# A change to a kernel

A Trainium2 kernel in raw Bass. Each change is traced through the code before it is run; then its result is given, and at the end why.

## The kernel

This version passes the check below. Parts that the changes do not touch are left out, as marked.

~~~python
import numpy as np
import concourse.bass as bass
import concourse.mybir as mybir
from concourse.alu_op_type import AluOpType as ALU
F32 = mybir.dt.float32
BF16 = mybir.dt.bfloat16
I32 = mybir.dt.int32
ACT = mybir.ActivationFunctionType
X = mybir.AxisListType.X
P = 128
B, L, D = 2, 1024, 128
T = B * L
NT = T // P
NTB = L // P
BLK = 512
NB = T // BLK
TPB = BLK // P
class Arena:
    def __init__(self, nc, words):
        self.t, self.words, self.top = nc.alloc_sbuf_tensor("arena", [P, words], F32), words, 0
    def reset(self):
        self.top = 0
    def take(self, shape, dtype=F32):
# ... lines 24 to 34 left out
class Count:
    def __init__(self, nc, name):
        self.sem, self.n = nc.alloc_semaphore(name), 0
    def on(self, instruction, by=1):
        instruction.then_inc(self.sem, by)
        self.n += by
        return self.n
class Core:
    def __init__(self, nc):
        self.nc, self.mem, self.named = nc, {}, {}
        self.pe, self.dve, self.act, self.pool, self.sp = nc.tensor, nc.vector, nc.scalar, nc.gpsimd, nc.sync
        self.own_dve, self.own_act, self.own_pool = (Count(nc, "own_" + n) for n in ("dve", "act", "pool"))
        self.loads = Count(nc, "loads")
        self.psum = nc.alloc_psum_tensor("psum", [P, 8, BLK], F32)
        self.turn = 0
# ... lines 50 to 60 left out
    def keep(self, name, shape, dtype=F32):
        self.mem[name] = self.nc.alloc_sbuf_tensor(name, shape, dtype)
    def sb(self, name, shape, dtype=F32):
        self.mem[name] = self.arena.take(shape, dtype)
        return self.mem[name]
    def load(self, name, source, shape, dtype=F32):
        self.loads.on(self.sp.dma_start(self.sb(name, shape, dtype)[:], source), 16)
# ... lines 68 to 70 left out
def norm_dve(c, x, eps, landed):
    dve, own, k = c.dve, c.own_dve, c.turn
    bn, mv, rs, xn = c.mem["bn"], c.mem["mv"], c.mem["rs"], c.mem["xn"]
# ... lines 74 to 87 left out
def norm_pe(c, banks):
    pe, ps, k, xn, ident = c.pe, c.psum, c.turn, c.mem["xn"], c.mem["ident"]
# ... lines 90 to 92 left out
            pe.wait_ge(c.sem("n_xnt"), NB * k + b - len(banks) + 1)
# ... lines 94 to 97 left out
    act, ps, k, rs = c.act, c.psum, c.turn, c.mem["rs"]
# ... lines 99 to 102 left out
        act.copy(out_at(b), ps[:, banks[b % len(banks)], :]).then_inc(c.sem("n_xnt"), 1)
# ... lines 104 to 109 left out
def logits_pe(c, name, weights):
    pe, ps, xnT, lt, S = c.pe, c.psum, c.mem["xnT"], c.mem["lt"], c.sem
    for b, bank in enumerate((0, 1, 3, 4)):
# ... lines 113 to 117 left out
        mm = pe.transpose(ps[:, 2, t * NE:(t + 1) * NE], lt[:, t // TPB, t % TPB * P:(t % TPB + 1) * P], c.mem["ident"][0:NE, 0:NE])
    mm.then_inc(S(name + "_lgt"), 1)
def logits_dve(c, name):
    for b, bank in enumerate((0, 1, 3, 4)):
        c.dve.wait_ge(c.sem(name + "_lg"), b + 1)
        c.dve.tensor_copy(c.mem["lt"][:, b, :], c.psum[0:NE, bank, :]).then_inc(c.sem(name + "_lt"), 1)
def route_pe(c, name, top):
    pe, ps, s, S = c.pe, c.psum, c.mem, c.sem
# ... lines 126 to 131 left out
    step = 2 * TPB
# ... lines 133 to 141 left out
def route_dve(c, name, bias, top):
    s, dve, own, ps, S = c.mem, c.dve, c.own_dve, c.psum, c.sem
# ... lines 144 to 147 left out
        dve.tensor_copy(s["values"][:, 0:2, k * NT:(k + 1) * NT], s["number"][:])
# ... lines 149 to 166 left out
    before, total = ps[:, 3, 0:NT * NE], ps[:, 4, 0:NT * NE]
# ... lines 168 to 180 left out
    step = 1
    while step <= NT:
        dve_step(c, dve.tensor_tensor(b[:, NT:2 * NT + 1, :], a[:, NT:2 * NT + 1, :],
                                      a[:, NT - step:2 * NT + 1 - step, :], ALU.add))
        a, b, step = b, a, 2 * step
    count = a[:, 2 * NT, :].unsqueeze(2).broadcast_to([P, NE, NT])
    more, tiles, begin, end, below = (s[n] for n in ("more", "tiles", "begin", "end", "below"))
    dve_step(c, dve.tensor_tensor(more[:], count, s["mult"][:].unsqueeze(1).broadcast_to([P, NE, NT]), ALU.is_gt))
# ... lines 189 to 206 left out
    n, TC, values = tiles_of(top), top * NT, s["values"]
    flat = lambda v: v.rearrange("p k t -> p (k t)")
    if top == 2:
        dve.wait_ge(S(name + "_gexp"), 1)
        g, rest = s["g"], s["rest"]
        part = lambda c0: values[:, c0, :].rearrange("p (k t) -> p k t", k=top)
# ... lines 213 to 221 left out
    step = 2 * TPB
# ... lines 223 to 231 left out
    after, owner, expert = s["after"], s["owner"], s["expert"]
# ... lines 233 to 263 left out
        self.t, self.pair, self.slot, self.turn = s - lag, (k - lag) % 2, (k - lag) % SLOTS, turn + (k - lag) // SLOTS
# ... lines 265 to 267 left out
def experts_pe(c, name, top, gated):
    pe, ps, m, S = c.pe, c.psum, c.mem, c.sem
    n, ident, wup, wdown = tiles_of(top), m["ident"], m["e_up"], m["e_down"]
# ... lines 271 to 281 left out
    def step(turn, k):
        x0, u, g, d = (Lag(turn, k, lag, n) for lag in range(4))
        if u.there:
            e = expert_of(c, pe, u.t)
            pe.wait_ge(copied, u.t + 1)
            pe.sem_inc(S("unread"), 1)
            pe.matmul(ps[:, u.pair, :], xt[:, u.pair, :], merged(wup[:, bass.ds(e, 1), 0:F]), start=True, stop=True).then_inc(up, 1)
        if not gated and x0.there:
            turn_x(turn, k)
        if d.there:
            ed = bass.ds(expert_of(c, pe, d.t), 1) if gated else slice(0, 1)
            pe.wait_ge(ready, d.t + 1)
            pe.wait_ge(hcopied, d.t + 1)
            pe.sem_inc(S("unread"), 1)
            for f in range(FC):
                mm = pe.matmul(ps[:, 5 + 2 * d.pair, 0:P], ht[:, f * P:(f + 1) * P], merged(wdown[:, ed, f * P:(f + 1) * P]),
                               start=f == 0, stop=f == FC - 1)
            mm.then_inc(down, 1)
        if g.there:
            pe.wait_ge(hidden, g.t + 1)
            for f in range(FC):
                mm = pe.transpose(ps[:, 4, f * P:(f + 1) * P], h[:, g.pair, f * P:(f + 1) * P], ident[:])
            mm.then_inc(hturned, 1)
        if gated and x0.there:
            turn_x(turn, k)
        if gated and u.there:
            pe.matmul(ps[:, 2 + u.pair, :], xt[:, u.pair, :], merged(wup[:, bass.ds(e, 1), F:2 * F]),
                      start=True, stop=True).then_inc(again, 1)
    steps(pe, n, step)
def experts_dve(c, name, top, gated):
    dve, ps, m, S = c.dve, c.psum, c.mem, c.sem
# ... lines 313 to 327 left out
    def step(turn, k):
        x0, u, g, d = (Lag(turn, k, lag, n) for lag in range(4))
        if not gated and u.there:
            e = expert_of(c, dve, u.t)
            dve.wait_ge(up, u.t + 1)
            dve.sem_inc(S("unread"), 1)
            dve.tensor_tensor(sg[:, u.pair, :], ps[:, u.pair, :], merged(m["e_bias"][:, bass.ds(e, 1), :]), ALU.add).then_inc(hidden, 1)
        if not gated and x0.there:
            turn_x(turn, k, x0)
        if d.there:
            if d.begun:
                dve.wait_ge(stored[d.slot], 16 * d.turn)
                dve.sem_inc(S("unread"), 1)
            dve.tensor_copy(m["e_to"][:, d.slot:d.slot + 1], m["target"][:, bass.ds(d.t, 1)]).then_inc(aimed, 1)
            dve.wait_ge(down, d.t + 1)
            yp = ps[:, 5 + 2 * d.pair, 0:P]
            if gated:
                dve.tensor_scalar(y[:, d.slot, :], yp, m["gate"][:, bass.ds(d.t, 1)], None, ALU.mult).then_inc(ready, 1)
            else:
                dve.tensor_copy(y[:, d.slot, :], yp).then_inc(ready, 1)
        if gated and x0.there:
            turn_x(turn, k, x0)
        if gated and u.there:
            dve.wait_ge(again, u.t + 1)
            dve.wait_ge(acted, u.t + 1)
            dve.tensor_tensor(h[:, u.pair, :], sg[:, u.pair, :], ps[:, 2 + u.pair, :], ALU.mult).then_inc(hidden, 1)
# ... lines 354 to 356 left out
def experts_act(c, name, top, gated):
    act, ps, m, S = c.act, c.psum, c.mem, c.sem
# ... lines 359 to 361 left out
    def step(turn, k):
        u, g = Lag(turn, k, 1, n), Lag(turn, k, 2, n)
        if u.there and gated:
            act.wait_ge(up, u.t + 1)
            act.activation(sg[:, u.pair, :], ps[:, u.pair, :], ACT.Silu).then_inc(acted, 1)
        if u.there and not gated:
            act.wait_ge(hidden, u.t + 1)
            act.activation(h[:, u.pair, :], sg[:, u.pair, :], ACT.Gelu).then_inc(acted, 1)
        if g.there:
            act.wait_ge(hturned, g.t + 1)
            act.copy(ht[:], ps[:, 4, :]).then_inc(hcopied, 1)
    steps(act, n, step)
def experts_pool(c, name, top, gated, src, dst):
    pool, m, S = c.pool, c.mem, c.sem
# ... lines 376 to 379 left out
    add = dict(compute_op=ALU.add) if gated else {}
# ... lines 381 to 386 left out
        pool.sem_inc(S("unread"), 1)
        index = bass.IndirectOffsetOnAxis(ap=m["e_from"][:, k:k + 1], axis=0)
        pool.indirect_dma_start(xs[:, k, :], None, src, index).then_inc(landed[k], 16)
    def scatter(turn, k, d):
# ... lines 391 to 394 left out
        pool.sem_inc(S("unread"), 1)
        pool.wait_ge(ready, d.t + 3)
        pool.sem_inc(S("unread"), 1)
        index = bass.IndirectOffsetOnAxis(ap=m["e_to"][:, d.slot:d.slot + 1], axis=0)
        pool.indirect_dma_start(dst, index, y[:, d.slot, :], None, **add).then_inc(stored[d.slot], 16)
    def step(turn, k):
        x0, d = Lag(turn, k, 0, n), Lag(turn, k, 3, n)
        if not gated and x0.there and x0.more:
            gather(x0.t + SLOTS, k)
        if d.there:
            scatter(turn, k, d)
        if gated and x0.there and x0.more:
            gather(x0.t + SLOTS, k)
# ... lines 408 to 410 left out
def results_sp(c, name, top, rows):
    for k in range(SLOTS):
        c.sp.wait_ge(c.sem(f"{name}_stored{k}"), 16 * (tiles_of(top) // SLOTS))
    for n in range(NB):
        at = slice(n * TPB, (n + 1) * TPB)
        c.sp.dma_start(c.mem["e_back"][:, at, :],
                       rows[n * BLK:(n + 1) * BLK].rearrange("(t p) d -> p t d", p=P)).then_inc(c.sem(f"{name}_back{n}"), 16)
def sorted_memory(c, w, top, up):
    n = tiles_of(top)
    for name, shape in (("lower", [P, NE * NE]), ("mult", [P, NT]), ("lanes", [P, P])):
# ... lines 421 to 426 left out
    for name, shape in (("lo", [P, NT, NE]), ("rank", [P, NT, NE]),
                        ("first", [P, NT, NE]), ("second", [P, NT, NE]), ("sel", [P, NT, NE]), ("pick", [P, NT, NE]),
                        ("l1", [P, NT]), ("l2", [P, NT]), ("g1", [P, NT]), ("g2", [P, NT]), ("ones", [P, P]),
                        ("scan0", [P, 2 * NT + 1, NE]), ("scan1", [P, 2 * NT + 1, NE]), ("more", [P, NE, NT]),
                        ("tiles", [P, NE]), ("begin", [P, NE]), ("end", [P, NE]), ("below", [P, NE, NE]),
                        ("row", [P, NT, NE]), ("pick2", [P, top, NT, NE]), ("rowf", [P, top, NT]),
# ... lines 433 to 439 left out
    for name, shape in (("cmp", [P, NT, NE, NE]), ("eq", [P, NT, NE, NE]), ("lower_b", [P, NE * NE]), ("at_lane", [P, top * NT, P]), ("at_tile", [P, top * NT, n]), ("carry", [P, top * NT, C, n]),
                        ("values", [P, C, top * NT]), ("lanes_b", [P, P]), ("tiles_b", [P, n]), ("lane_b", [P, top, NT]),
                        ("tile_b", [P, top, NT])):
        c.sb(name, shape, BF16)
    for name, shape in (("rest", [P, 2, top, NT]), ("found", [P, C, n])):
# ... lines 445 to 462 left out
def rows_out_sp(c, name, k):
    c.sp.wait_ge(c.sem("n_row"), NT * (c.turn + 1))
    c.sp.dma_start(c.rows_x[k].rearrange("(t p) d -> p t d", p=P), c.mem["xn"][:]).then_inc(c.sem(name + "_rows"), 16)
# ... lines 466 to 471 left out
def ffn0_dve(c, x):
    dve, own = c.dve, c.own_dve
    norm_dve(c, x, 1e-5, None)
    dve.wait_ge(c.loads.sem, c.loads.n)
# ... lines 476 to 478 left out
    for n in range(NB):
        dve.wait_ge(c.sem(f"f0_back{n}"), 16)
        xb = x[:, n * TPB:(n + 1) * TPB, :]
        own.on(dve.tensor_tensor(xb, xb, c.mem["e_back"][:, n * TPB:(n + 1) * TPB, :], ALU.add))
def ffn0_pe(c):
    norm_pe(c, (6, 7))
    c.pe.wait_ge(c.loads.sem, c.loads.n)
# ... lines 486 to 506 left out
def ffn1_sp(c, w, x, out):
    for name in ("up", "down", "bias"):
        source = w["f1_" + name]
        c.sp.dma_start(c.mem["e_" + name][:], source.partition_broadcast(P) if name == "bias" else source).then_inc(c.sem("f1_weights"), 16)
# ... lines 511 to 517 left out
def ffn1_dve(c, x):
    m, dve, own, S = c.mem, c.dve, c.own_dve, c.sem
    bc = lambda v, k: m[v][:].unsqueeze(1).broadcast_to([P, k, D])
    norm_dve(c, x, 1e-5, None)
    dve.wait_ge(c.loads.sem, c.loads.n)
# ... lines 523 to 543 left out
    for n in range(NB):
        at = slice(n * TPB, (n + 1) * TPB)
        dve.wait_ge(S("f1_scaled"), n + 1)
        dve_step(c, dve.tensor_tensor(back[:, at, :], back[:, at, :], bc("f1_gamma", TPB), ALU.mult))
        dve.tensor_tensor(x[:, at, :], x[:, at, :], back[:, at, :], ALU.add).then_inc(S("f1_done"), 1)
def ffn1_act(c):
    m, act, S = c.mem, c.act, c.sem
    y, back, rs, off = m["xn"], m["e_back"], m["rs"], m["f1_off"]
# ... lines 552 to 556 left out
    for t in range(NT):
        z = act.activation(back[:, t, :], y[:, t, :], ACT.Identity, scale=rs[:, t:t + 1], bias=off[:, t:t + 1])
        if t % TPB == TPB - 1:
            z.then_inc(S("f1_scaled"), 1)
def ffn1_pe(c):
    norm_pe(c, (6, 7))
    c.pe.wait_ge(c.loads.sem, c.loads.n)
    logits_pe(c, "f1", c.mem["f1_rw"][:])
    route_pe(c, "f1", 1)
    experts_pe(c, "f1", 1, False)
def ffn1(c, w, x, out):
    ffn1_sp(c, w, x, out)
    ffn1_dve(c, x)
    ffn1_pe(c)
    ffn1_act(c)
    experts_pool(c, "f1", 1, False, c.rows_x[1], c.rows_y[1])
def ffn1_layout(a, out):
    out["f1_rw"] = a["L1_ffn_Wr"].T
    out["f1_up"] = a["L1_ffn_W1"].transpose(1, 0, 2)
    out["f1_bias"] = a["L1_ffn_b1"]
    out["f1_down"] = a["L1_ffn_Wo"].reshape(FC, P, D).transpose(1, 0, 2).reshape(P, 1, F)
    out["f1_bo"], out["f1_gamma"], out["f1_beta"] = a["L1_ffn_bo"], a["L1_ffn_gamma"], a["L1_ffn_beta"]
# ... lines 579 to 589 stand in the diff
    c.load("a1_bcol", w["a1_bcol"], [D, 4])
    c.load("a1_bv", w["a1_bv"].partition_broadcast(P), [P, D])
# ... lines 592 to 734 stand in the diff
                                 m["a1_sin"][:, lpos:lpos + BLK], ALU.add, ALU.mult).then_inc(S("a1_tt"), 1)
        dve.wait_ge(S("a1_tt"), n + 1)
# ... lines 737 to 783 stand in the diff
            sums[:, :, :, 0:HD], m["a1_rd"][:, k].unsqueeze(3).broadcast_to([P, NTB, HG, HD]),
            ALU.mult).then_inc(S("a1_at"), 1)
    dve.wait_ge(S("a1_biased"), 1)
# ... lines 787 to 920 stand in the diff
    attn1_act(c)
    attn1_dve(c, x)
    attn1_pool(c, x)
def attn1_layout(a, out):
    swap = np.arange(D).reshape(-1, 2)[:, ::-1].reshape(-1)
    for n in ("q", "k"):
        out[f"a1_w{n}"] = a[f"L1_attn_W{n}"].T
        out[f"a1_w{n}s"] = a[f"L1_attn_W{n}"][swap].T
    out["a1_wv"] = a["L1_attn_Wv"].T
    out["a1_wo"] = a["L1_attn_Wo"].T
    bq, bk = a["L1_attn_bq"], a["L1_attn_bk"]
    out["a1_bcol"] = np.stack([bq, bq[swap], bk, bk[swap]], 1)
    out["a1_bv"], out["a1_bo"] = a["L1_attn_bv"], a["L1_attn_bo"]
    f = np.float32
    inv = (f(1.0) / f(10000.0) ** (np.arange(0, HD, 2, dtype=f) / f(HD))).astype(f)
    ang = np.repeat(np.arange(L, dtype=f)[:, None] * inv[None, :], 2, axis=1).T
    sign = np.where(np.arange(HD) % 2 == 0, f(-1), f(1))[:, None]
    out["a1_cos"] = np.tile(np.cos(ang), (NH, 1)).astype(f)
    out["a1_sin"] = np.tile(np.sin(ang) * sign, (NH, 1)).astype(f)
H0, DK = 4, 32
CH = 32
NCH = L // CH
# ... lines 943 to 948 left out
BS, BU, BO = (slice(k * CH, (k + 1) * CH) for k in range(3))
FIRS = ((1, 0, 1), (2, 1, 2), (3, 3, 8))
UNITS = ((5,), (1, 2), (3, 0))
HEADS = [slice(32 * h, 32 * h + 32) for h in range(H0)]
def attn0_memory(c, w):
    for n, shape in (("w3", [D, 3, D]), ("bw", [D, D]), ("w1x", [D, D]), ("w1s", [P, D]), ("w2", [D, 24]),
                     ("b1", [D, 1]), ("tapc", [D, 2, 4]), ("ow", [D, D]), ("onorm", [D, 1]), ("fw1", [D, 1]), ("fw", [P, 44]),
# ... lines 956 to 1010 left out
def attn0_sp(c, scr_a, scr_t):
    sp, m, S = c.sp, c.mem, c.sem
# ... lines 1013 to 1015 left out
    for j in range(4):
        for g in range(H0):
            sp.dma_start(v4[32 * j:32 * j + 32, g, :, PAD + j:PAD + L],
                         br[32 * g:32 * g + 32, 5, :].rearrange("p (b t) -> p b t", b=B)[:, :, 0:L - j]).then_inc(S("a0_v4"), 16)
# ... lines 1020 to 1032 left out
def attn0_pool(c):
    pool, m, S = c.pool, c.mem, c.sem
    v4, kk, op, br, tmp = m["v4"], m["kk"], m["op"], m["br"], m["tmp"]
    pool.memset(op[:, NCH], 0.0).then_inc(S("a0_opz"), 1)
    pool.wait_ge(c.loads.sem, c.loads.n)
# ... lines 1038 to 1040 left out
    for b in range(B):
        pool.tensor_copy(op[:, 0:NCH, b, QT, :],
                         kk[:, 0, b * L:(b + 1) * L].rearrange("p (n i) -> p n i", i=CH)).then_inc(S("a0_qtok"), 1)
# ... lines 1044 to 1057 left out
def attn0_dve(c, x):
    dve, own, ps, m, S = c.dve, c.own_dve, c.psum, c.mem, c.sem
    bt, tt, op, br, kk, am, xnd, asub = (m[n] for n in ("bt", "tt", "op", "br", "kk", "am", "xnd", "asub"))
    z2, csum, sbuf, st, uh = (m[n] for n in ("z2", "csum", "sbuf", "st", "uh"))
# ... lines 1062 to 1067 left out
    dve.wait_ge(c.loads.sem, c.loads.n)
    dve.tensor_tensor(m["a0_wf"][:], m["a0_w3"][:, 0, :].unsqueeze(1).broadcast_to([D, 4, D]),
                      m["taps"], ALU.mult).then_inc(S("a0_wf"), 1)
    for n in range(NB):
# ... lines 1072 to 1075 left out
        for j in range(4):
            for s in range(2):
                tap, src, dst = m["a0_tapc"][:, s, j:j + 1], z2[:, s, b, t0 + j:t0 + j + BLK], csum[:, n % 2, s, :]
                if j == 0:
                    dve.tensor_scalar(dst, src, tap, None, ALU.mult).then_inc(S("a0_conv"), 1)
                else:
                    dve.wait_ge(S("a0_conv"), 8 * n + 2 * j + s - 1)
                    dve.scalar_tensor_tensor(dst, src, tap, dst, ALU.mult, ALU.add).then_inc(S("a0_conv"), 1)
    dve.wait_ge(S("a0_conv_out"), NB)
    dve_step(c, dve.tensor_scalar(bt[:], bt[:], 0.5, 0.5, ALU.mult, ALU.add))
    dve.tensor_tensor(m["a0_wfir"][:], m["a0_fw"][:].unsqueeze(2).broadcast_to([P, 44, 32]),
                      m["a0_diag"][:].unsqueeze(1).broadcast_to([P, 44, 32]), ALU.mult).then_inc(S("a0_wfir"), 1)
    own.on(dve.tensor_tensor(xnd, br[:, 5, :], bt[:], ALU.mult))
    for n in range(2 * NB):
        s, sl = key_query(n)
        dve.wait_ge(S("a0_rn"), n + 1)
        dve.tensor_tensor(kk[:, s, sl], kk[:, s, sl], ps[:, n, :], ALU.mult).then_inc(S("a0_qk"), 1)
# ... lines 1093 to 1097 left out
    for b in range(B):
        for g in range(GR):
# ... lines 1100 to 1104 left out
            dve.tensor_tensor(op[:, 4 * g:4 * g + 4, b, AT, :], prods[:, :, 0, :],
                              m["a0_incl"][:].unsqueeze(1).broadcast_to([P, 4, CH]), ALU.mult).then_inc(S("a0_am"), 1)
# ... lines 1107 to 1146 left out
    raw, stt, sqb, fu, part, tmp, lo, mh, wexp = (m[n] for n in ("raw", "stt", "sqb", "fu", "part", "tmp", "a0_lo", "a0_m", "wexp"))
# ... lines 1148 to 1182 left out
    for n in range(NB):
        sl, t = block_sl(n), tmp[:, n % 2]
        for s in range(S6):
            k = n * S6 + s
            dve.wait_ge(S("a0_wt"), k + 1)
            to = fu[:, sl] if s == 0 else t[:, s - 1, :]
# ... lines 1189 to 1205 left out
    for n in range(NB):
        dve.wait_ge(S("a0_out"), n + 1)
        xb = x[:, n * TPB:(n + 1) * TPB, :]
        own.on(dve.tensor_tensor(xb, xb, ps[:, n, :].rearrange("p (t d) -> p t d", d=D), ALU.add))
def attn0_act(c):
    act, own, ps, m, S = c.act, c.own_act, c.psum, c.mem, c.sem
    xp, z2, csum, kk, bt, br, sq, kbuf, ab = (m[n] for n in ("xp", "z2", "csum", "kk", "bt", "br", "sq", "kbuf", "ab"))
    norm_act(c, (6, 7), lambda b: xp[:, b // 2, 3 + b % 2 * BLK:3 + b % 2 * BLK + BLK])
    act.wait_ge(c.loads.sem, c.loads.n)
    for n in range(NB):
        b, t0, sl, base = n // 2, n % 2 * BLK, block_sl(n), 4 * (n % 2)
# ... lines 1217 to 1255 left out
        for i, (s, _, _) in enumerate(FIRS):
# ... lines 1257 to 1273 left out
    act.activation(g0, g0, ACT.Ln, bias=1.0).then_inc(S("a0_softplus"), 1)
# ... lines 1275 to 1287 left out
            act.sem_inc(S("unread"), 1)
# ... lines 1289 to 1333 left out
def attn0_pe(c):
    pe, ps, m, S = c.pe, c.psum, c.mem, c.sem
    xp, kk, br, sq, ab, kbuf, v4 = (m[n] for n in ("xp", "kk", "br", "sq", "ab", "kbuf", "v4"))
# ... lines 1337 to 1340 left out
    for n in range(NB):
        b, t0, base = n // 2, n % 2 * BLK, 4 * (n % 2)
# ... lines 1343 to 1379 left out
        for i, (_, g0, ng) in enumerate(FIRS):
# ... lines 1381 to 1392 left out
    sbuf, st, uh, op = m["sbuf"], m["st"], m["uh"], m["op"]
# ... lines 1394 to 1396 left out
            pe.sem_inc(S("unread"), 1)
# ... lines 1398 to 1421 left out
            pe.sem_inc(S("unread"), 1)
            for b in range(B):
                pe.wait_ge(S("a0_sc"), n * B + b + 1)
                pe.sem_inc(S("unread"), 1)
# ... lines 1426 to 1432 left out
                pe.sem_inc(S("unread"), 1)
# ... lines 1434 to 1441 left out
                pe.sem_inc(S("unread"), 1)
# ... lines 1443 to 1547 left out
    for n, shape in (("x", [P, NT, D]), ("xn", [P, NT, D]), ("xnT", [P, T + 8]), ("bn", [P, NT, 6]),
                     ("mv", [P, NT, 2]), ("rs", [P, NT]), ("ident", [P, P]), ("zero", [P, D])):
        c.keep(n, shape)
    c.sp.dma_start(c.mem["ident"][:], w["ident"]).then_inc(c.sem("ident"), 16)
# ... lines 1552 to 1566 left out
    c.pe.wait_ge(c.sem("ident"), 16)
# ... lines 1568 to 1571 left out
    c.turn = 1
# ... lines 1573 to 1577 left out
    c.turn = 2
# ... lines 1579 to 1583 left out
    c.turn = 3
# ... lines 1585 to 1598 left out
~~~

## The check

Each version is built for the chip and then run in the instruction-level simulator with its race detector on. The run must end, and the outputs must be finite and agree with the reference within bounds. A version can fail by a data race, a semaphore race, a deadlock, NaN or inf, wrong values, a read of memory that it has not written, or a refusal by the build. The simulator fills memory that was never written with NaN and refuses most reads of bytes that still belong to an earlier tile.

## Change 1, to the kernel above

~~~diff
--- before.py
+++ after.py
@@ -579,11 +579,17 @@
 NH, HD = 16, 8
 NG = 4
 HG = NH // NG
-KR = 9 * HD
+PAIRS = 7
+KR = PAIRS * HD
 KA = KR + 3
+S1B = 64
 QH = L // BLK
 U = 2 * NTB
 G = B * NG
+TILES = 2 * U
+AHEAD = 26
+UNITS1 = ((1, 0), (1, 1), (0, 0), (0, 1), (1, 2), (1, 3), (0, 2), (0, 3))
+FAST = 4
 def attn1_memory(c, w):
     for n in ("wq", "wqs", "wk", "wks", "wv", "wo"):
         c.load("a1_" + n, w["a1_" + n], [D, D])
@@ -592,143 +598,150 @@
     c.load("a1_bo", w["a1_bo"].partition_broadcast(P), [P, D])
     c.load("a1_cos", w["a1_cos"], [D, L])
     c.load("a1_sin", w["a1_sin"], [D, L])
-    c.sb("a1_t", [P, 2, 2, BLK])
-    c.sb("a1_part", [P, 2, 3, BLK], BF16)
+    c.sb("a1_part", [P, 4, 3, BLK], BF16)
     c.sb("a1_v", [P, NT, D])
     c.sb("a1_q", [P, NG, HG, L], BF16)
     c.sb("a1_k", [P, NG, HG, L], BF16)
     c.sb("a1_va", [P, NTB, NH, 32])
     c.sb("a1_p", [P, 2 * HG, BLK])
     c.sb("a1_o", [P, B * NG * QH, BLK])
+    c.mem["a1_t"] = c.mem["a1_o"][:, 8:16, :].rearrange("p (n k) t -> p n k t", k=2)
     c.sb("a1_mx", [P, 2, HG * 4])
-    c.sb("a1_mr", [P, HG * 4])
+    c.sb("a1_mn", [P, 2, HG * 4])
     c.sb("a1_ms", [P, 3, 32], BF16)
     c.sb("a1_mt", [P, 3, 32], BF16)
     c.sb("a1_rd", [P, 2, NTB, HG])
-def prime_order(project, project_v, max_tile, max_rows):
-    for b in range(QH):
-        project(2 * b)
-        project(2 * b + 1)
-        project_v(b)
-    project(4)
-    project(5)
-    project_v(2)
-    project(6)
-    for t in range(32):
-        if t == 4:
-            project(7)
-        if t == 8:
-            project_v(3)
-        max_tile(t)
-        if t % 16 == 15:
-            max_rows(t // 16)
-def nothing(*_):
-    return None
+def tile_at(n):
+    return n // 32, n % 32 // 16, n % 16 // 4, n % 4
+def banks_of(n):
+    return ((0, 1), (2, 7))[n % 2]
+def tiles_before(u):
+    return [n for n in (2 * u + AHEAD, 2 * u + AHEAD + 1) if n < TILES]
 def attn1_pe(c):
     pe, ps, m, S = c.pe, c.psum, c.mem, c.sem
     xnT, q, kk, va, pt, o = m["xnT"], m["a1_q"], m["a1_k"], m["a1_va"], m["a1_p"], m["a1_o"]
     norm_pe(c, (4, 5))
     pe.wait_ge(c.loads.sem, c.loads.n)
-    pe.sem_inc(S("a1_pv"), U + 2)
     def project(n):
-        b, what = divmod(n, 2)
+        what, b = UNITS1[n]
         pe.wait_ge(S("n_xnt"), NB * c.turn + b + 1)
         if n >= 2:
             pe.wait_ge(S("a1_tt"), n - 1)
-        if b >= 1:
-            pe.wait_ge(S("a1_v"), b)
         xs = xnT[:, b * BLK:(b + 1) * BLK]
         w1, w2 = (("a1_wq", "a1_wqs"), ("a1_wk", "a1_wks"))[what]
-        bank1, bank2 = ((0, 1), (2, 7))[what]
+        bank1, bank2 = banks_of(n)
         pe.matmul(ps[:, bank1, :], m[w1][:], xs, start=True, stop=True)
         pe.matmul(ps[:, bank2, :], m[w2][:], xs, start=True, stop=True).then_inc(S("a1_proj"), 1)
     def project_v(b):
-        pe.wait_ge(S("a1_tt"), 2 * b + 1)
+        pe.wait_ge(S("n_xnt"), NB * c.turn + NB)
         for j in range(TPB):
-            mm = pe.matmul(ps[:, 0, j * D:(j + 1) * D], xnT[:, (b * TPB + j) * P:(b * TPB + j + 1) * P],
+            mm = pe.matmul(ps[:, 3 + b, j * D:(j + 1) * D], xnT[:, (b * TPB + j) * P:(b * TPB + j + 1) * P],
                            m["a1_wv"][:], start=True, stop=True)
         mm.then_inc(S("a1_vp"), 1)
-    def max_tile(st, k, t):
-        qh, h, qt = t // 16, (t % 16) // 4, t % 4
-        bank = 3 + 2 * (t % 2)
-        pe.wait_ge(S("a1_red"), st * 32 + t + 1)
-        for half in range(2):
-            mm = pe.matmul(ps[:, bank + half, :], q[0:KR, k, h, (qh * 4 + qt) * P:(qh * 4 + qt + 1) * P],
-                           kk[0:KR, k, h, half * BLK:(half + 1) * BLK], start=True, stop=True)
-        mm.then_inc(S("a1_s1"), 1)
-    def first_tile(t):
-        if t == 0:
-            pe.wait_ge(S("a1_ones_v"), 1)
-            pe.wait_ge(S("a1_load0"), 32)
-        max_tile(0, 0, t)
-    prime_order(project, project_v, first_tile, nothing)
-    pe.wait_ge(S("a1_v"), NB)
-    pe.wait_ge(S("a1_tt"), 2 * NB)
-    def step(st, k, i, kn):
-        pe.wait_ge(S("a1_va"), st + 1)
-        pe.wait_ge(S(f"a1_load{kn}"), 32 * (i + (2 if kn == 0 else 1)))
-        for u in range(U + 1):
-            qh, kb = divmod(u, NTB)
-            if u < U:
-                if kb == 0:
-                    pe.wait_ge(S(f"a1_mrow{qh}"), 16 * (st + 2))
-                for h in range(HG):
-                    n = u * HG + h
-                    pe.wait_ge(S("a1_exp"), st * (U * HG) + (n + 2 if n else n + 4))
-                    pe.matmul(ps[:, n % 3, :], kk[0:KA, k, h, kb * P:(kb + 1) * P],
-                              q[0:KA, k, h, qh * BLK:(qh + 1) * BLK], start=True, stop=True).then_inc(S("a1_s2"), 1)
-                    if h % 2 == 1:
-                        max_tile(st + 1, kn, 2 * u + h // 2)
-            if u >= 1:
-                uu = u - 1
-                qh1, kb1 = divmod(uu, NTB)
-                pe.wait_ge(S("a1_exp"), st * (U * HG) + (uu * HG + HG + 4))
-                if kb1 == 0:
-                    pe.wait_ge(S("a1_o"), st * QH + qh1 + 1)
-                for h in range(HG):
-                    mm = pe.matmul(ps[32 * h:32 * h + 32, 7, :], va[:, kb1, k * HG + h, :],
-                                   pt[:, (uu % 2) * HG + h, :], start=kb1 == 0, stop=kb1 == NTB - 1,
-                                   skip_group_check=True)
-                mm.then_inc(S("a1_pv"), 1)
-    with pe.Fori(0, B) as i:
-        for k in range(NG):
-            step(i * NG + k, k, i, (k + 1) % NG)
-    pe.wait_ge(S("a1_o"), G * QH + 1)
-    pe.wait_ge(S("a1_red"), (G + 1) * 32 + 2)
-    pe.wait_ge(S("a1_exp"), G * U * HG + 4)
-    for n in range(G):
+    def max_half(n, half):
+        g, qh, h, qt = tile_at(n)
+        k, bank = g % NG, 3 + 2 * (n % 2)
+        if half == 0:
+            if n == 0:
+                pe.wait_ge(S("a1_v"), NB)
+                pe.wait_ge(S("a1_first"), 3 * 16)
+            if n == 16:
+                pe.wait_ge(S("a1_second"), 16)
+            if n >= 32 and n % 32 == 0:
+                pe.wait_ge(S(f"a1_one{g}"), 2 * 16)
+            if n >= 2:
+                pe.wait_ge(S("a1_red"), n - 1)
+        rows = slice(S1B, S1B + KR)
+        mm = pe.matmul(ps[:, bank + half, :], q[rows, k, h, (qh * 4 + qt) * P:(qh * 4 + qt + 1) * P],
+                       kk[rows, k, h, half * BLK:(half + 1) * BLK], start=True, stop=True)
+        if half == 1:
+            mm.then_inc(S("a1_s1"), 1)
+    def scores(u, h):
+        st, qh, kb = u // U, u % U // NTB, u % NTB
+        k, n = st % NG, u * HG + h
+        if h == 0 and u % U == 0:
+            pe.wait_ge(S(f"a1_two{st}"), 2 * 16)
+        if h == 0 and kb == 0:
+            pe.wait_ge(S(f"a1_mrow{qh}"), 16 * (st + 1))
+        if n >= 3:
+            pe.wait_ge(S("a1_exp"), n - 2)
+        pe.matmul(ps[:, n % 3, :], kk[0:KA, k, h, kb * P:(kb + 1) * P],
+                  q[0:KA, k, h, qh * BLK:(qh + 1) * BLK], start=True, stop=True).then_inc(S("a1_s2"), 1)
+    def values(u):
+        st, qh, kb = u // U, u % U // NTB, u % NTB
+        if kb == 0:
+            pe.wait_ge(S("a1_va"), min(st + 1, NG) if st < NG else st + 1)
+            if u >= NTB:
+                pe.wait_ge(S("a1_o"), u // NTB)
+        pe.wait_ge(S("a1_exp"), u * HG + HG)
+        for h in range(HG):
+            mm = pe.matmul(ps[32 * h:32 * h + 32, 7, :], va[:, kb, (st % NG) * HG + h, :],
+                           pt[:, (u % 2) * HG + h, :], start=kb == 0, stop=kb == NTB - 1, skip_group_check=True)
+        mm.then_inc(S("a1_pv"), 1)
+    def out_turned(n):
         k = n % 2
         if n >= 2:
             pe.wait_ge(S("a1_at"), n - 1)
+        pe.wait_ge(S("a1_red"), TILES)
+        pe.wait_ge(S("a1_o"), QH * (n + 1))
         for j in range(NTB):
-            mm = pe.transpose(ps[:, 2 * k + j // TPB, j % TPB * P:(j % TPB + 1) * P],
+            mm = pe.transpose(ps[:, 3 + 2 * k + j // TPB, j % TPB * P:(j % TPB + 1) * P],
                               o[:, n * QH + j // TPB, j % TPB * P:(j % TPB + 1) * P], m["ident"][:])
         mm.then_inc(S("a1_ot"), 1)
+    project(0)
+    project(1)
+    for b in range(NB):
+        project_v(b)
+    project(2)
+    project(3)
+    project(4)
+    project(5)
+    for n in range(AHEAD):
+        max_half(n, 0)
+        max_half(n, 1)
+        if n == 8:
+            project(6)
+        if n == 12:
+            project(7)
+    pe.wait_ge(S("a1_tt"), 8)
+    for u in range(G * U):
+        beside = tiles_before(u)
+        for i, n in enumerate(beside or (None, None)):
+            scores(u, 2 * i)
+            if n is not None:
+                max_half(n, 0)
+            scores(u, 2 * i + 1)
+            if n is not None:
+                max_half(n, 1)
+            if i == 0 and u:
+                values(u - 1)
+        if not beside and u >= G * U - G + 1:
+            out_turned(u - (G * U - G + 1))
+    values(G * U - 1)
+    out_turned(G - 1)
     for b in range(NB):
         pe.wait_ge(S("a1_at"), (b // QH + 1) * NG)
         for j in range(TPB):
-            mm = pe.transpose(ps[:, 4 + b, j * P:(j + 1) * P], m["xn"][:, b * TPB + j, :], m["ident"][:])
+            mm = pe.transpose(ps[:, b % 3, j * P:(j + 1) * P], m["xn"][:, b * TPB + j, :], m["ident"][:])
         mm.then_inc(S("a1_att"), 1)
-    pe.wait_ge(S("a1_at"), G)
+        if b == 2:
+            pe.wait_ge(S("a1_ct"), 1)
     for b in range(NB):
         pe.wait_ge(S("a1_ct"), b + 1)
         for j in range(TPB):
-            mm = pe.matmul(ps[:, b, j * D:(j + 1) * D], xnT[:, (b * TPB + j) * P:(b * TPB + j + 1) * P],
+            mm = pe.matmul(ps[:, 3 + b, j * D:(j + 1) * D], xnT[:, (b * TPB + j) * P:(b * TPB + j + 1) * P],
                            m["a1_wo"][:], start=True, stop=True)
         mm.then_inc(S("a1_out"), 1)
 def attn1_dve(c, x):
     dve, own, ps, m, S = c.dve, c.own_dve, c.psum, c.mem, c.sem
-    v, mx, mr, msp, mt = m["a1_v"], m["a1_mx"], m["a1_mr"], m["a1_ms"], m["a1_mt"]
+    v, mx, msp, mt, part = m["a1_v"], m["a1_mx"], m["a1_ms"], m["a1_mt"], m["a1_part"]
     norm_dve(c, x, 1e-5, None)
     dve.wait_ge(c.loads.sem, c.loads.n)
-    dve.sem_inc(S("a1_red"), 2)
     def project(n):
-        b, what = divmod(n, 2)
-        lpos, b1, t = (b * BLK) % L, 2 * what, m["a1_t"][:, what]
-        bank1, bank2 = ((0, 1), (2, 7))[what]
+        what, b = UNITS1[n]
+        lpos, b1, t = (b * BLK) % L, 2 * what, m["a1_t"][:, n]
+        bank1, bank2 = banks_of(n)
         dve.wait_ge(S("a1_proj"), n + 1)
-        if n >= 2:
-            dve.wait_ge(S("a1_r2"), n - 1)
         own.on(dve.scalar_tensor_tensor(t[:, 0, :], ps[:, bank1, :], m["a1_bcol"][:, b1:b1 + 1],
                                         m["a1_cos"][:, lpos:lpos + BLK], ALU.add, ALU.mult))
         dve.scalar_tensor_tensor(t[:, 1, :], ps[:, bank2, :], m["a1_bcol"][:, b1 + 1:b1 + 2],
@@ -737,47 +750,43 @@
         dve.tensor_tensor(t[:, 0, :], t[:, 0, :], t[:, 1, :], ALU.add).then_inc(S("a1_r0"), 1)
     def project_v(b):
         dve.wait_ge(S("a1_vp"), b + 1)
-        dve.tensor_tensor(v[:, b * TPB:(b + 1) * TPB, :], ps[:, 0, :].rearrange("p (t d) -> p t d", d=D),
+        dve.tensor_tensor(v[:, b * TPB:(b + 1) * TPB, :], ps[:, 3 + b, :].rearrange("p (t d) -> p t d", d=D),
                           m["a1_bv"][:].unsqueeze(1).broadcast_to([P, TPB, D]), ALU.add).then_inc(S("a1_v"), 1)
-    def max_tile(st, t):
-        qh, h, qt = t // 16, (t % 16) // 4, t % 4
-        bank = 3 + 2 * (t % 2)
-        dve.wait_ge(S("a1_s1"), st * 32 + t + 1)
+    def max_tile(n):
+        g, qh, h, qt = tile_at(n)
+        bank, e = 3 + 2 * (n % 2), 2 * g + qh
+        if n % 16 == 0 and e >= 2:
+            dve.wait_ge(S("a1_mn"), e - 1)
+        dve.wait_ge(S("a1_s1"), n + 1)
         dve.tensor_reduce(mx[:, qh, h * 4 + qt:h * 4 + qt + 1],
                           ps[:, bank:bank + 2, :].rearrange("p a b -> p (a b)"), X, ALU.max).then_inc(S("a1_red"), 1)
-    def max_rows(st, qh):
-        e = st * 2 + qh
-        n = HG * 4
-        dve.wait_ge(S("a1_red"), st * 32 + 16 * qh + 18)
-        dve.tensor_scalar(msp[:, 0, 0:n], mx[:, qh, :], -1.0, None, ALU.mult).then_inc(S("a1_chain"), 1)
-        dve.wait_ge(S("a1_chain"), e * 4 + 1)
-        dve.scalar_tensor_tensor(mr[:], mx[:, qh, :], -1.0, msp[:, 0, 0:n], ALU.mult, ALU.subtract).then_inc(S("a1_chain"), 1)
-        dve.wait_ge(S("a1_chain"), e * 4 + 2)
-        dve.tensor_copy(msp[:, 1, 0:n], mr[:]).then_inc(S("a1_chain"), 1)
-        dve.wait_ge(S("a1_chain"), e * 4 + 3)
-        dve.tensor_tensor(msp[:, 2, 0:n], mr[:], msp[:, 1, 0:n], ALU.subtract).then_inc(S("a1_chain"), 1)
-        dve.wait_ge(S("a1_chain"), e * 4 + 4)
-        dve.wait_ge(S("a1_ms"), 64 * (e + 1))
+    def max_rows(e):
+        dve.wait_ge(S("a1_split"), e + 1)
+        if e:
+            dve.wait_ge(S("a1_ms"), 64 * e)
         dve.transpose(mt[:].rearrange("p a b -> p (a b)"), msp[:].rearrange("p a b -> p (a b)")).then_inc(S("a1_mc"), 1)
-    def first_tile(t):
-        if t == 0:
-            dve.wait_ge(S("a1_idle"), 1)
-        max_tile(0, t)
-    prime_order(project, project_v, first_tile, lambda qh: max_rows(0, qh))
-    with dve.Fori(0, B) as i:
-        for k in range(NG):
-            st = i * NG + k
-            for u in range(U):
-                if u == NTB:
-                    max_rows(st + 1, 0)
-                for half in range(2):
-                    max_tile(st + 1, 2 * u + half)
-            max_rows(st + 1, 1)
-    dve.wait_ge(S("a1_red"), (G + 1) * 32 + 2)
+    project(0)
+    project(1)
+    project_v(0)
+    project_v(1)
+    project(2)
+    t, p2 = m["a1_t"][:, 2], part[:, 2]
+    dve.wait_ge(S("a1_h0"), 3)
+    dve.tensor_tensor(t[:, 1, :], t[:, 0, :], p2[:, 0, :], ALU.subtract).then_inc(S("a1_r1q"), 1)
+    project_v(2)
+    dve.wait_ge(S("a1_h1"), 3)
+    dve.tensor_tensor(p2[:, 2, :], t[:, 1, :], p2[:, 1, :], ALU.subtract).then_inc(S("a1_r2q"), 1)
+    project(3)
+    project_v(3)
+    for n in range(TILES):
+        max_tile(n)
+        if n >= 19 and (n - 19) % 16 == 0:
+            max_rows((n - 19) // 16)
+    max_rows(2 * G - 1)
     for n in range(G):
         b, g, k = n // NG, n % NG, n % 2
         dve.wait_ge(S("a1_ot"), n + 1)
-        sums = ps[:, 2 * k:2 * k + 2, :].rearrange("p a b -> p (a b)").rearrange("p (t h d) -> p t h d", t=NTB, d=32)
+        sums = ps[:, 3 + 2 * k:5 + 2 * k, :].rearrange("p a b -> p (a b)").rearrange("p (t h d) -> p t h d", t=NTB, d=32)
         dve_step(c, dve.reciprocal(m["a1_rd"][:, k], sums[:, :, :, HD]))
         dve.tensor_tensor(
             m["xn"][:, b * NTB:(b + 1) * NTB, g * 32:(g + 1) * 32].rearrange("p t (h d) -> p t h d", d=HD),
@@ -787,134 +796,210 @@
     for b in range(NB):
         dve.wait_ge(S("a1_out"), b + 1)
         xb = x[:, b * TPB:(b + 1) * TPB, :]
-        own.on(dve.tensor_tensor(xb, xb, ps[:, b, :].rearrange("p (t d) -> p t d", d=D), ALU.add))
+        own.on(dve.tensor_tensor(xb, xb, ps[:, 3 + b, :].rearrange("p (t d) -> p t d", d=D), ALU.add))
 def attn1_act(c):
     act, ps, m, S = c.act, c.psum, c.mem, c.sem
     pt, o = m["a1_p"], m["a1_o"]
     norm_act(c, (4, 5), xnt_block(c))
     act.wait_ge(c.loads.sem, c.loads.n)
-    act.sem_inc(S("a1_exp"), 4)
-    act.sem_inc(S("a1_o"), 1)
-    def project(n):
-        b, what = divmod(n, 2)
-        t, part = m["a1_t"][:, what], m["a1_part"][:, what]
+    def leading(n):
+        if n >= 4:
+            act.wait_ge(S(f"a1_st{n - 4}"), 48)
         act.wait_ge(S("a1_r0"), n + 1)
-        if n >= 2:
-            act.wait_ge(S(f"a1_st{2 * ((b - 1) // 2) + what}"), 48 * ((b - 1) % 2 + 1))
-        act.copy(part[:, 0, :], t[:, 0, :]).then_inc(S("a1_h0"), 1)
-        act.wait_ge(S("a1_r1"), n + 1)
-        act.copy(part[:, 1, :], t[:, 1, :]).then_inc(S("a1_h1"), 1)
-    prime_order(project, nothing, nothing, nothing)
-    with act.Fori(0, B) as i:
-        for k in range(NG):
-            st = i * NG + k
-            for u in range(U + 1):
-                if u < U:
-                    for h in range(HG):
-                        n = u * HG + h
-                        act.wait_ge(S("a1_s2"), st * (U * HG) + n + 1)
-                        if h == 0:
-                            act.wait_ge(S("a1_pv"), st * U + u + U + 1)
-                        act.activation(pt[:, (u % 2) * HG + h, :], ps[:, n % 3, :], ACT.Exp,
-                                       scale=float(HD) ** -0.5).then_inc(S("a1_exp"), 1)
-                uu = u - 1
-                if u >= 1 and uu % NTB == NTB - 1:
-                    act.wait_ge(S("a1_pv"), st * U + uu + U + 3)
-                    act.sem_inc(S("unread"), 1)
-                    act.copy(o[:, bass.ds(i * (NG * QH) + (k * QH + uu // NTB), 1), :].rearrange("p o q -> p (o q)"),
-                             ps[:, 7, :]).then_inc(S("a1_o"), 1)
+        act.copy(m["a1_part"][:, n % 4, 0, :], m["a1_t"][:, n % 4, 0, :]).then_inc(S("a1_h0"), 1)
+    def following(n):
+        if n == 2:
+            act.wait_ge(S("a1_r1q"), 1)
+        else:
+            act.wait_ge(S("a1_r1"), n + 1 if n < 2 else n)
+        act.copy(m["a1_part"][:, n % 4, 1, :], m["a1_t"][:, n % 4, 1, :]).then_inc(S("a1_h1"), 1)
+    def biased(n):
+        what, b = UNITS1[n]
+        act.wait_ge(S("a1_proj"), n + 1)
+        act.wait_ge(S("a1_r2"), n - 4 + 1 if n < 6 else n - 4)
+        if n == 6:
+            act.wait_ge(S("a1_r2q"), 1)
+        for k, bank in enumerate(banks_of(n)):
+            z = act.activation(m["a1_t"][:, n % 4, k, :], ps[:, bank, :], ACT.Identity,
+                               bias=m["a1_bcol"][:, 2 * what + k:2 * what + k + 1])
+        z.then_inc(S("a1_tt"), 1)
+    leading(0)
+    leading(1)
+    following(0)
+    leading(2)
+    following(1)
+    following(2)
+    leading(3)
+    following(3)
+    biased(4)
+    biased(5)
+    leading(4)
+    following(4)
+    biased(6)
+    leading(5)
+    following(5)
+    biased(7)
+    leading(6)
+    following(6)
+    leading(7)
+    following(7)
+    for u in range(G * U):
+        for h in range(HG):
+            n = u * HG + h
+            act.wait_ge(S("a1_s2"), n + 1)
+            if h == 0 and u >= 2:
+                act.wait_ge(S("a1_pv"), u - 1)
+            act.activation(pt[:, (u % 2) * HG + h, :], ps[:, n % 3, :], ACT.Exp, scale=float(HD) ** -0.5).then_inc(S("a1_exp"), 1)
+        if u and u % NTB == 0:
+            act.wait_ge(S("a1_pv"), u)
+            act.copy(o[:, u // NTB - 1, :], ps[:, 7, :]).then_inc(S("a1_o"), 1)
+    act.wait_ge(S("a1_pv"), G * U)
+    act.copy(o[:, G * QH - 1, :], ps[:, 7, :]).then_inc(S("a1_o"), 1)
     for b in range(NB):
         act.wait_ge(S("a1_att"), b + 1)
-        act.copy(m["xnT"][:, b * BLK:(b + 1) * BLK], ps[:, 4 + b, :]).then_inc(S("a1_ct"), 1)
+        act.copy(m["xnT"][:, b * BLK:(b + 1) * BLK], ps[:, b % 3, :]).then_inc(S("a1_ct"), 1)
+def pool_step(c, instruction):
+    c.own_pool.on(instruction)
+    c.pool.wait_ge(c.own_pool.sem, c.own_pool.n)
 def attn1_pool(c, x):
     pool, own, m, S = c.pool, c.own_pool, c.mem, c.sem
-    va, v = m["a1_va"], m["a1_v"]
-    pool.wait_ge(c.loads.sem, c.loads.n)
-    own.on(pool.memset(va[:], 0.0))
-    pool.wait_ge(own.sem, own.n)
-    pool.memset(va[:, :, :, HD:HD + 1], 1.0).then_inc(S("a1_ones_v"), 1)
+    va, v, mx, mn, msp = m["a1_va"], m["a1_v"], m["a1_mx"], m["a1_mn"], m["a1_ms"]
     two = float(np.frombuffer(np.array([0x3F803F80], np.uint32).tobytes(), np.float32)[0])
-    kwords = m["a1_k"][64:96].rearrange("p g h t -> p (g h t)").bitcast(F32)
-    pool.wait_ge(S("a1_ones_v"), 1)
+    kwords = m["a1_k"][32:64].rearrange("p g h t -> p (g h t)").bitcast(F32)
     pool.memset(kwords, two).then_inc(S("a1_ones_k"), 1)
     pool.wait_ge(S("a1_ones_k"), 1)
-    pool.memset(m["a1_ms"][:], 0.0).then_inc(S("a1_idle"), 1)
-    def project(n):
-        what = n % 2
-        t, part = m["a1_t"][:, what], m["a1_part"][:, what]
+    pool_step(c, pool.memset(va[:], 0.0))
+    pool_step(c, pool.memset(va[:, :, :, HD:HD + 1], 1.0))
+    pool_step(c, pool.memset(msp[:], 0.0))
+    pool.wait_ge(c.loads.sem, c.loads.n)
+    def subtract(n):
+        k = n if n < 2 else n - 1
+        t, part = m["a1_t"][:, n % 4], m["a1_part"][:, n % 4]
         pool.wait_ge(S("a1_h0"), n + 1)
         pool.tensor_tensor(t[:, 1, :], t[:, 0, :], part[:, 0, :], ALU.subtract).then_inc(S("a1_r1"), 1)
+        pool.wait_ge(S("a1_r1"), k + 1)
         pool.wait_ge(S("a1_h1"), n + 1)
         pool.tensor_tensor(part[:, 2, :], t[:, 1, :], part[:, 1, :], ALU.subtract).then_inc(S("a1_r2"), 1)
-    prime_order(project, nothing, nothing, nothing)
+        pool.wait_ge(S("a1_r2"), k + 1)
+    def rotate(n):
+        what, b = UNITS1[n]
+        lpos, t = (b * BLK) % L, m["a1_t"][:, n % 4]
+        pool.wait_ge(S("a1_tt"), n + 1)
+        pool_step(c, pool.tensor_tensor(t[:, 0, :], t[:, 0, :], m["a1_cos"][:, lpos:lpos + BLK], ALU.mult))
+        pool_step(c, pool.tensor_tensor(t[:, 1, :], t[:, 1, :], m["a1_sin"][:, lpos:lpos + BLK], ALU.mult))
+        pool.tensor_tensor(t[:, 0, :], t[:, 0, :], t[:, 1, :], ALU.add).then_inc(S("a1_r0"), 1)
+        pool.wait_ge(S("a1_r0"), n + 1)
+        subtract(n)
+    def values(st):
+        k, b = st % NG, st // NG
+        if st >= NG:
+            pool.wait_ge(S("a1_pv"), (st - NG + 1) * U)
+        pool.tensor_copy(va[:, :, k * HG:(k + 1) * HG, 0:HD],
+                         v[:, b * NTB:(b + 1) * NTB, k * HG * HD:(k + 1) * HG * HD].rearrange("p t (h d) -> p t h d", d=HD)).then_inc(S("a1_va"), 1)
+        pool.wait_ge(S("a1_va"), st + 1)
+    def split_rows(e):
+        k = e % 2
+        pool.wait_ge(S("a1_red"), 16 * (e + 1))
+        pool.tensor_scalar(mn[:, 0], mx[:, k, :], -1.0, None, ALU.mult).then_inc(S("a1_mn"), 1)
+        pool.wait_ge(S("a1_mn"), e + 1)
+        if e:
+            pool.wait_ge(S("a1_mc"), e)
+        pool_step(c, pool.tensor_copy(msp[:, 0, 0:16], mn[:, 0]))
+        pool_step(c, pool.tensor_tensor(mn[:, 1], mn[:, 0], msp[:, 0, 0:16], ALU.subtract))
+        pool_step(c, pool.tensor_copy(msp[:, 1, 0:16], mn[:, 1]))
+        pool.tensor_tensor(msp[:, 2, 0:16], mn[:, 1], msp[:, 1, 0:16], ALU.subtract).then_inc(S("a1_split"), 1)
+        pool.wait_ge(S("a1_split"), e + 1)
+    subtract(0)
+    subtract(1)
+    subtract(3)
     pool.wait_ge(S("a1_v"), NB)
+    for st in range(NG):
+        values(st)
+    rotate(4)
+    rotate(5)
+    rotate(6)
+    split_rows(0)
+    rotate(7)
+    split_rows(1)
+    split_rows(2)
     pool.tensor_tensor(x[:], x[:], m["a1_bo"][:].unsqueeze(1).broadcast_to([P, NT, D]), ALU.add).then_inc(S("a1_biased"), 1)
-    with pool.Fori(0, B) as i:
-        for k in range(NG):
-            st = i * NG + k
-            pool.wait_ge(S("a1_pv"), st * U + U + 1)
-            pool.tensor_copy(
-                va[:, :, k * HG:(k + 1) * HG, 0:HD],
-                v[:, bass.ds(i * NTB, NTB), k * HG * HD:(k + 1) * HG * HD].rearrange("p t (h d) -> p t h d", d=HD)).then_inc(S("a1_va"), 1)
+    pool.wait_ge(S("a1_biased"), 1)
+    for e in range(3, 2 * G):
+        split_rows(e)
+        if e >= 6 and e % 2 == 0 and e // 2 + 1 < G:
+            values(e // 2 + 1)
 def attn1_sp(c):
     nc, sp, m, S = c.nc, c.sp, c.mem, c.sem
     q, kk, mt = m["a1_q"], m["a1_k"], m["a1_mt"]
-    scr_q = nc.dram_tensor("scr_q", [NH, HD, 9, T], BF16, kind="Internal").ap()
-    scr_k = nc.dram_tensor("scr_k", [NH, HD, 9, T], BF16, kind="Internal").ap()
+    scr = [nc.dram_tensor(f"scr_{n}", [NH, HD, PAIRS, T], BF16, kind="Internal").ap() for n in "qk"]
     scr_m = nc.dram_tensor("scr_m", [2, 3, HG * 4, 4, 32], BF16, kind="Internal").ap()
-    sp.sem_inc(S("a1_ms"), 64)
+    def store(n):
+        what, b = UNITS1[n]
+        to = scr[what].rearrange("h d r t -> (h d) r t")[:, :, b * BLK:(b + 1) * BLK]
+        for third in range(3):
+            if third < 2:
+                sp.wait_ge(S(("a1_h0", "a1_h1")[third]), n + 1)
+            elif n == 2:
+                sp.wait_ge(S("a1_r2q"), 1)
+            else:
+                sp.wait_ge(S("a1_r2"), n + 1 if n < 2 else n)
+            rows = to[:, 3 * third:min(3 * third + 3, PAIRS), :] if what == 0 else to[:, third:PAIRS:3, :]
+            sp.dma_start(rows, m["a1_part"][:, n % 4, third, :].unsqueeze(1).broadcast_to([P, rows.shape[1], BLK])).then_inc(S(f"a1_st{n}"), 16)
+    def load(what, base, k, at, to, sem):
+        sp.dma_start((q, kk)[what][base:base + KR, k, :, to],
+                     scr[what][k * HG:(k + 1) * HG, :, :, at].rearrange("h d r t -> (d r) h t")).then_inc(S(sem), 16)
+    def group(base, g, name):
+        k, b = g % NG, g // NG
+        for what in (1, 0):
+            load(what, base, k, slice(b * L, (b + 1) * L), slice(0, L), name)
+    def max_rows(e):
+        g, qh = e // 2, e % 2
+        sp.wait_ge(S("a1_mc"), e + 1)
+        for r in range(4):
+            sp.dma_start(scr_m[qh, :, :, r, :].rearrange("a i j -> i a j"), mt[32 * r:32 * r + 16]).then_inc(S("a1_ms"), 16)
+        sp.wait_ge(S("a1_ms"), 64 * (e + 1))
+        if g >= 1:
+            sp.wait_ge(S("a1_s2"), 1)
+        sp.dma_start(q[KR:KA, g % NG, :, qh * BLK:(qh + 1) * BLK],
+                     scr_m[qh].rearrange("a (h t) r j -> a h (t r j)", h=HG)).then_inc(S(f"a1_mrow{qh}"), 16)
+    block = [slice(b * BLK, (b + 1) * BLK) for b in range(QH)]
+    store(0)
+    store(1)
+    sp.wait_ge(S("a1_ones_k"), 1)
+    sp.wait_ge(S("a1_st0"), 48)
+    load(1, S1B, 0, block[0], block[0], "a1_first")
+    store(2)
+    sp.wait_ge(S("a1_st1"), 48)
+    load(1, S1B, 0, block[1], block[1], "a1_first")
+    sp.wait_ge(S("a1_st2"), 48)
+    load(0, S1B, 0, block[0], block[0], "a1_first")
+    store(3)
+    sp.wait_ge(S("a1_st3"), 48)
+    load(0, S1B, 0, block[1], block[1], "a1_second")
+    for g in range(NG):
+        group(0, g, f"a1_two{g}")
+        if g + 1 < NG:
+            group(S1B, g + 1, f"a1_one{g + 1}")
+        if g == 1:
+            max_rows(0)
+    for n in range(4, 6):
+        store(n)
+    max_rows(1)
+    for n in range(6, 8):
+        store(n)
+    for n in range(4, 8):
+        sp.wait_ge(S(f"a1_st{n}"), 48)
+    max_rows(2)
+    for e in range(3, 2 * G):
+        max_rows(e)
+        if e % 2 == 1 and e // 2 + 3 < G:
+            g = e // 2 + 3
+            sp.wait_ge(S("a1_s1"), 32 * (g - NG + 1))
+            group(S1B, g, f"a1_one{g}")
+            sp.wait_ge(S("a1_pv"), U * (g - NG + 1))
+            group(0, g, f"a1_two{g}")
     for qh in range(2):
-        sp.sem_inc(S(f"a1_mrow{qh}"), 16)
-    def project(n):
-        b, what = divmod(n, 2)
-        part, scr = m["a1_part"][:, what], (scr_q, scr_k)[what]
-        for third in range(3):
-            to = scr.rearrange("h d r t -> (h d) r t")[:, :, b * BLK:(b + 1) * BLK]
-            to = to[:, 3 * third:3 * third + 3, :] if what == 0 else to[:, bass.ds(third, 3, 3), :]
-            sp.wait_ge(S(("a1_h0", "a1_h1", "a1_r2")[third]), n + 1)
-            sp.dma_start(to, part[:, third, :].unsqueeze(1).broadcast_to([P, 3, BLK])).then_inc(S(f"a1_st{2 * (b // 2) + what}"), 16)
-    def load(bsel, k):
-        for dst, scr in ((q, scr_q), (kk, scr_k)):
-            src = scr[k * HG:(k + 1) * HG].rearrange("h d r (b t) -> b (d r) h t", b=B)[bsel]
-            if not isinstance(bsel, int):
-                src = src.rearrange("o r h t -> (o r) h t")
-            sp.dma_start(dst[0:KR, k, :, :], src).then_inc(S(f"a1_load{k}"), 16)
-    def max_rows(st, k, qh):
-        e, n = st * 2 + qh, HG * 4
-        sp.wait_ge(S("a1_mc"), e + 1)
-        sp.wait_ge(S(f"a1_mrow{qh}"), 16 * (st + 1))
-        for r in range(4):
-            sp.dma_start(scr_m[qh, :, :, r, :].rearrange("a i j -> i a j"), mt[32 * r:32 * r + n]).then_inc(S("a1_ms"), 16)
-        sp.wait_ge(S("a1_ms"), 64 * (e + 2))
-        sp.dma_start(q[KR:KA, k, :, qh * BLK:(qh + 1) * BLK],
-                     scr_m[qh].rearrange("a (h t) r j -> a h (t r j)", h=HG)).then_inc(S(f"a1_mrow{qh}"), 16)
-    for b in range(QH):
-        project(2 * b)
-        project(2 * b + 1)
-    sp.wait_ge(S("a1_st0"), 96)
-    sp.wait_ge(S("a1_st1"), 96)
-    sp.wait_ge(S("a1_ones_k"), 1)
-    load(0, 0)
-    load(0, 1)
-    project(4)
-    project(5)
-    project(6)
-    project(7)
-    max_rows(0, 0, 0)
-    max_rows(0, 0, 1)
-    sp.wait_ge(S("a1_st2"), 96)
-    sp.wait_ge(S("a1_st3"), 96)
-    with sp.Fori(0, B) as i:
-        for k in range(NG):
-            st = i * NG + k
-            sp.wait_ge(S("a1_pv"), st * U + 2)
-            load(bass.ds(i, 1) if k < 2 else bass.ds(i * -1 + 1, 1), (k + 2) % NG)
-            max_rows(st + 1, (k + 1) % NG, 0)
-            max_rows(st + 1, (k + 1) % NG, 1)
-    for k in range(NG):
-        sp.wait_ge(S(f"a1_load{k}"), 96 if k < 2 else 64)
-    for qh in range(2):
-        sp.wait_ge(S(f"a1_mrow{qh}"), 16 * (G + 2))
+        sp.wait_ge(S(f"a1_mrow{qh}"), 16 * G)
 def attn1(c, w, x):
     attn1_sp(c)
     attn1_pe(c)
~~~

### Trace

1. The diff, in order.
- Constants: `PAIRS = 7`, `KR` 72 to 56, `S1B = 64`, `TILES = 2 * U`, `AHEAD = 26`, `UNITS1`.
- Memory: `a1_t` becomes a view of `a1_o[:, 8:16]`; `a1_part` gets 4 slots; `a1_mr` goes and `a1_mn` comes.
- PE: the loops over `B` are unrolled. `max_half` reads partitions 64..119 into banks 3..6, `scores` uses banks 0..2, `values` bank 7, `project_v` banks 3..6, `out_turned` banks 3..6.
- DVE: `project` for 0..3, the q residuals of unit 2, `max_tile(n)`, `max_rows(e)`.
- ACT: `leading`, `following`, `biased`, then the exp loop.
- Pool: ones at `a1_k[32:64]`, `subtract`, `rotate`, `values`, `split_rows`.
- SP: `store`, `load`, `group`, `max_rows`, with semaphores `a1_st{n}`, `a1_one{g}`, `a1_two{g}`, `a1_mrow{qh}`.

2. Sizes. `NTB = L // P` = 8, `U = 2 * NTB` = 16, `G = B * NG` = 8, `QH` = 2. Removing `a1_t` frees 8192 bytes per partition; `a1_part` adds 6144 and the `a1_mn`/`a1_mr` exchange adds 64. Space shrinks.

3. Row layout. KR = 56, KA = 59. Ones are written at partitions 32..63 of `a1_k`; SP waits for `a1_ones_k` before any load; loads at base 0 cover 0..55, so 56..58 keep ones for the max rows. Pairs: q takes thirds 0,0,0,1,1,1,2 and k takes 0,1,2,0,1,2,0 (`third:PAIRS:3` gives 3, 2, 2 rows). Only two tiny products are dropped. Layout agrees on both sides.

4. Does a row-tile collision arise, with `max_half` on partitions 64..119 and `scores` on 0..58? The Trainium skill's PSUM page forbids different row tiles in one bank at the same time. `bank = 3 + 2 * (n % 2)` against `n % 3` keeps banks 3..6 and 0..2 apart.

5. Start-up semaphores. `a1_tt` 1..4 come from DVE; ACT's `biased(4)` follows `leading(3)`, which waits `a1_r0` 4, so increments keep order. `a1_r2` from Pool counts units 0,1,3,4..7 as 1..7, with unit 2 on `a1_r2q`; `biased(4)` waits 1, `biased(5)` 2, `biased(6)` 2 plus `a1_r2q`, `biased(7)` 3. Each matches the old owner of slot n % 4. `leading(n)` for n of 4 or more waits `a1_st{n-4}` 48, so a part slot is read out before reuse.

6. Start-up progress. PE does `project` 0..5 and `project_v`, then `max_half(0)` waits `a1_v` 4 and `a1_first` 48. SP supplies the three loads after stores 0..2. `project(6)` comes after tile 8 and `project(7)` after tile 12, before DVE's first `max_rows`, so ACT's `biased(6)` and `biased(7)` are fed. Pool gets through `rotate(6)` and `split_rows(0)`; DVE's `max_rows(0)` at n = 19 gets `a1_split` 1; `a1_mc` becomes 1; SP's `max_rows(0)` runs. No cycle up to here.

7. Tile count. `tile_at(n)` takes group `n // 32`, and there are G = 8 groups, so the work spans 256 tiles. `TILES = 2 * U` gives 32. Is that compensated elsewhere? PE limits tiles with `if n < TILES`: the prologue issues 0..25, u = 0 gives 26 and 27, u = 1 gives 28 and 29, u = 2 gives 30 and 31, and u = 3 asks for 32 and 33, which are filtered out. DVE runs `for n in range(TILES)`, also 0..31. `a1_red` is incremented only in `max_tile`, once per tile, so its final value is 32.

8. Consumers of `a1_red`. Pool `split_rows(e)` waits `16 * (e + 1)`: e = 0 needs 16, e = 1 needs 32, e = 2 needs 48. The call order is `split_rows(0)`, `rotate(7)`, `split_rows(1)`, `split_rows(2)`. The third waits for 48 against a maximum of 32 and never returns. Pool stops there, with `a1_split` at 2; `a1_biased` is never signalled.

9. DVE in the same state. In its 32 tiles, `n >= 19 and (n - 19) % 16 == 0` holds only at n = 19, so only `max_rows(0)` runs there (n = 35 does not exist). Next comes `max_rows(2 * G - 1)`, e = 15, waiting `a1_split` 16. Its value stays 2. DVE stops with `a1_mc` = 1.

10. SP and PE. SP's `max_rows(1)` waits `a1_mc` 2, which stays 1. PE runs u = 0..7 on `a1_mrow0` 16, then at u = 8 (qh = 1, kb = 0) waits `a1_mrow1` 16, which only SP's `max_rows(1)` would raise. ACT then waits for `a1_s2` of the next scores. All five engines are blocked.

11. Could something fail sooner? Max matmuls 0..15 read only the q block 0 and k blocks 0 and 1 covered by `a1_first`; tile 16 waits `a1_second`. Scores at u = 0 wait `a1_two0` 32 and `a1_mrow0` 16. `values(0)` waits `a1_va`, and bank 7 has been read by ACT's `biased(7)`, closed by `pe.wait_ge(S("a1_tt"), 8)`. No unordered access shows in the part reached. The stepped slice `third:PAIRS:3` is new there; nothing printed shows it refused.

12. Later places, with 256 tiles in mind. `max_rows(e)` would fall at u = 8e - 4, before PE needs it at u = 8e, and SP's group waits on `a1_pv` would be met in time. So the loop design holds, and the constant alone breaks it.

13. Weighing. Pool's wait for `a1_red` 48 cannot be met on any schedule, and DVE's wait for `a1_split` 16 follows from it. A stop with every engine waiting is the certain and first failure expected; a build refusal over the stepped slice is a remote alternative.

Verdict before the run: it deadlocks (chance of passing: 2 in 100).

### Result

The version deadlocked.

~~~text
DeadlockException: Deadlock detected!
simulate(): machine quiescent with 6 timeline(s) still parked — deadlock:
  The program has branches, so an instruction said to be still to come may never run.
  Core 0: PL is stuck at I-8205 (TensorScalarPtr, kernel.py:903): a1_red (Sem116) is 32 and must be >= 48. Everything found on this core that adds to it has run; DVE I-8048 (TensorReduce, kernel.py:761) is the last in program order.
  Core 0: DVE is stuck at I-8050 (EventSemaphore, just before kernel.py:767): a1_split (Sem128) is 2 and must be >= 16. PL I-8214 (TensorTensor, kernel.py:910) would add 1, but comes 5 instructions after I-8205, where PL is stuck; 13 more instructions would add to it.
  Core 0: ACT is stuck at I-6777 (EventSemaphore, just before kernel.py:852): a1_s2 (Sem246) is 32 and must be >= 33. PE I-4900 (Matmult, kernel.py:668) would add 1, but comes 1 instruction after I-4899, where PE is stuck; 479 more instructions would add to it.
  Core 0: SP is stuck at I-4468 (DMACopy, kernel.py:959): a1_mc (Sem235) is 1 and must be >= 2. DVE I-8051 (StreamTranspose, kernel.py:767) would add 1, but comes 1 instruction after I-8050, where DVE is stuck.
  Core 0: PE is stuck at I-4899 (EventSemaphore, just before kernel.py:668): a1_mrow1 (Sem243) is 0 and must be >= 16. SP I-4473 (DMACopy, kernel.py:963) would add 16, but comes 4 instructions after I-4468, where SP is stuck; 7 more instructions would add to it.
~~~

## Trying a fix

Steps 7 and 8 found it. `TILES = 2 * U` gives 32 where `tile_at` spans 256, so Pool's wait for `a1_red` stands at 32 against 48, and DVE, SP, PE and ACT park behind it. The repair must supply 32 tiles for each of the `G` groups.

~~~diff
--- before.py
+++ after.py
@@ -587,5 +587,5 @@
 U = 2 * NTB
 G = B * NG
-TILES = 2 * U
+TILES = 2 * U * G
 AHEAD = 26
 UNITS1 = ((1, 0), (1, 1), (0, 0), (0, 1), (1, 2), (1, 3), (0, 2), (0, 3))
~~~

With 256 tiles, `a1_red` reaches the 256 that `split_rows(15)` needs, and DVE calls `max_rows` for e = 0..14 in its loop, then 15. PE issues its last tiles at u = 114, before u = 120 needs row block 15 and before `out_turned` starts. No space is added. Groups 4 to 7 now run for the first time, so reloads of `a1_q` and the reused `scr_m` could show a hidden race; their waits appear ordered through PE. Chance of passing: 86 in 100.

The patched version passed the check.

The pass confirms that 256 tiles let every wait on `a1_red` be met, and that in the simulator groups 4 to 7 run without the hidden race that the forecast feared; the patched version was not run on a chip. The patch cures the fault. It writes no new wait into the code: the waits of tiles 32 to 255 are the change's own, and `out_turned`'s wait on `a1_red` rises with `TILES` from 32 to 256. It gives up no part of the change, and its single line was tested alone.

## Why change 1 failed

The deciding rule, from code and message: a wait must not exceed all increments ever made. Before the change the loop over `B` and `NG` protected these lines, with 32 tiles a stage.

On a chip (not run) the same wait could not be met; the Trainium skill's hang page lists unsatisfiable semaphore waits as a cause of hangs.

The trace in hindsight. The forecast was right. Steps 7 and 8 decided it. Steps 9 and 10 agree with the message; step 10 names ACT's wait on `a1_s2` without its numbers.

Step 12 is false at both ends with "would fall at u = 8e - 4". For e = 0 the call is at tile 19, inside the prologue. For e = 15, tile 259 does not exist, so the call follows tile 255, which PE issues at u = 114, not 116. The middle values hold.

The patched version's pass settles, for build and simulator, step 11's doubt over the stepped slice `third:PAIRS:3` and step 12's claim that "the constant alone breaks it".

To carry over. When nested stage loops are flattened into one running index, multiply out the new total and compare it with the largest wait on the semaphore that the loop feeds; here 32 increments met a first unreachable wait of 48.
